# Cross-attention kernel in raw Bass: rescheduling of the context-magnitude spread in the shared job bank of PSUM, and the PE waits on added residuals

A Trainium2 kernel in raw Bass, reviewed for correctness before it was run.

## The reference

~~~python
import numpy as np
import jax
import jax.numpy as jnp
def _softmax(x, axis=-1):
    return jax.nn.softmax(x, axis=axis)
def _gelu(x):
    return jax.nn.gelu(x, approximate=True)
def _silu(x):
    return jax.nn.silu(x)
def _sigmoid(x):
    return jax.nn.sigmoid(x)
def _layernorm(x, axis=-1, eps=1e-05):
    m = jnp.mean(x, axis=axis, keepdims=True)
    v = jnp.var(x, axis=axis, keepdims=True)
    return (x - m) / jnp.sqrt(v + eps)
def _scatter_add(tgt, idx, src, axis=0):
    return tgt.at[idx].add(src)
def _segment_sum(src, seg, n):
    return jax.ops.segment_sum(src, seg, n)
kernel_name = 'mk_xattn_seq_d1_seqx_r8_e6c2ed'
def setup_inputs(seed: int=0):
    np.random.seed(seed)
    _w = jnp.asarray
    def _rec_inputs():
        import jax
        import jax.numpy as jnp
        _rk = jax.random.key(seed)
        x = -0.0002928 + 1 * jax.random.normal(jax.random.fold_in(_rk, 1), (16, 100, 128), jnp.float32)
        _lenS = 100 - jax.random.randint(jax.random.fold_in(_rk, 7), (16,), 0, max(1, 100 // 4) + 1, jnp.int32)
        _lenS2 = 1444 - jax.random.randint(jax.random.fold_in(_rk, 8), (16,), 0, max(1, 1444 // 4) + 1, jnp.int32)
        _ctx_1024P = jax.random.normal(jax.random.fold_in(_rk, 11), (16, 16, 128), jnp.float32)
        _ctx_1024c = jax.random.dirichlet(jax.random.fold_in(_rk, 511), 0.3 * jnp.ones((16,), jnp.float32), (16, 1444))
        _ctx_1024t = jnp.einsum('bsk,bkd->bsd', _ctx_1024c, _ctx_1024P)
        _ctx_1024t = _ctx_1024t * jax.lax.rsqrt(jnp.mean(jnp.square(_ctx_1024t)) + 1e-12) * 0.953939
        ctx_1024 = -1.39393e-06 + 0.999914 * (_ctx_1024t + 0.3 * jax.random.normal(jax.random.fold_in(_rk, 611), (16, 1444, 128), jnp.float32))
        return (x, ctx_1024)
    x, ctx_1024 = _rec_inputs()
    def _L0_xattn_setup():
        import jax, jax.numpy as jnp
        import numpy as np
        B, L, D_E = (2, 256, 128)
        H, D_Q = (16, 64)
        EPS = 1e-05
        key = jax.random.key(seed)
        ks = jax.random.split(key, 12)
        s_in = 1.0 / np.sqrt(D_E)
        s_mid = 1.0 / np.sqrt(H * D_Q)
        return {'pre_q': jax.random.normal(ks[0], (B, L, D_E), jnp.float32), 'pre_k': jax.random.normal(ks[1], (B, L, D_E), jnp.float32), 'Wq': jax.random.normal(ks[2], (D_E, H * D_Q), jnp.float32) * s_in, 'bq': jnp.zeros((H * D_Q,), jnp.float32), 'Wk': jax.random.normal(ks[3], (D_E, H * D_Q), jnp.float32) * s_in, 'bk': jnp.zeros((H * D_Q,), jnp.float32), 'Wv': jax.random.normal(ks[4], (D_E, H * D_Q), jnp.float32) * s_in, 'bv': jnp.zeros((H * D_Q,), jnp.float32), 'Wo': jax.random.normal(ks[5], (H * D_Q, D_E), jnp.float32) * s_mid, 'bo': jnp.zeros((D_E,), jnp.float32), 'gamma': jnp.ones((D_E,), jnp.float32), 'beta': jnp.zeros((D_E,), jnp.float32)}
    _L0_xattn_all = _L0_xattn_setup()
    _L0_xattn_in = {k: v for k, v in _L0_xattn_all.items() if k in ('Wq', 'bq', 'Wk', 'bk', 'Wv', 'bv', 'Wo', 'bo', 'gamma', 'beta')}
    del _L0_xattn_all
    return {'x': x, 'ctx_1024': ctx_1024, 'L0_xattn_Wq': _L0_xattn_in['Wq'], 'L0_xattn_bq': _L0_xattn_in['bq'], 'L0_xattn_Wk': _L0_xattn_in['Wk'], 'L0_xattn_bk': _L0_xattn_in['bk'], 'L0_xattn_Wv': _L0_xattn_in['Wv'], 'L0_xattn_bv': _L0_xattn_in['bv'], 'L0_xattn_Wo': _L0_xattn_in['Wo'], 'L0_xattn_bo': _L0_xattn_in['bo'], 'L0_xattn_gamma': _L0_xattn_in['gamma'], 'L0_xattn_beta': _L0_xattn_in['beta']}
def reference(x, ctx_1024, L0_xattn_Wq, L0_xattn_bq, L0_xattn_Wk, L0_xattn_bk, L0_xattn_Wv, L0_xattn_bv, L0_xattn_Wo, L0_xattn_bo, L0_xattn_gamma, L0_xattn_beta):
    import jax
    import jax.numpy as jnp
    def _L0_xattn_ref(pre_q, pre_k, Wq, bq, Wk, bk, Wv, bv, Wo, bo, gamma, beta):
        import jax, jax.numpy as jnp
        import numpy as np
        B, L, D_E = (2, 256, 128)
        H, D_Q = (16, 64)
        EPS = 1e-05
        b, ql, _ = pre_q.shape
        kl = pre_k.shape[1]
        q = (pre_q @ Wq + bq).reshape(b, ql, H, D_Q)
        k = (pre_k @ Wk + bk).reshape(b, kl, H, D_Q)
        v = (pre_k @ Wv + bv).reshape(b, kl, H, D_Q)
        scores = jnp.einsum('bqhd,bkhd->bhqk', q, k) / jnp.sqrt(jnp.float32(D_Q))
        attn = jax.nn.softmax(scores, axis=-1)
        ctx = jnp.einsum('bhqk,bkhd->bqhd', attn, v).reshape(b, ql, H * D_Q)
        out = ctx @ Wo + bo
        x = pre_q + out
        mu = jnp.mean(x, axis=-1, keepdims=True)
        var = jnp.mean(jnp.square(x - mu), axis=-1, keepdims=True)
        return (x - mu) * jax.lax.rsqrt(var + EPS) * gamma + beta
    x = _L0_xattn_ref(x, ctx_1024, L0_xattn_Wq, L0_xattn_bq, L0_xattn_Wk, L0_xattn_bk, L0_xattn_Wv, L0_xattn_bv, L0_xattn_Wo, L0_xattn_bo, L0_xattn_gamma, L0_xattn_beta)
    return x
_drawn_inputs = setup_inputs
def setup_inputs(seed=0):
    import zlib
    import numpy as np
    out = dict(_drawn_inputs(seed))
    spreads = {'L0_xattn_bq': (0.0, 0.417),
     'L0_xattn_bk': (0.0, 0.8),
     'L0_xattn_bv': (0.0, 0.1),
     'L0_xattn_bo': (0.0, 0.1),
     'L0_xattn_gamma': (1.0, 0.2),
     'L0_xattn_beta': (0.0, 0.1)}
    factors = {}
    for name, (base, spread) in spreads.items():
        noise = np.random.default_rng([zlib.crc32(name.encode()), seed]).standard_normal(out[name].shape)
        drawn = base * np.exp(spread * noise) if base else spread * noise
        out[name] = jnp.asarray(drawn.astype(out[name].dtype))
    for name, factor in factors.items():
        out[name] = (out[name] * factor).astype(out[name].dtype)
    return out
~~~

## The kernel before

This version failed with a data race:

~~~text
PsumBankConflict: PSUM bank conflict (core 0): DVE READ(ps) and the earlier PE WRITE(ps) both use PSUM bank 7, partitions 0-31, and nothing orders them: the earlier instruction is PE instruction #763 and engine DVE is only synchronized with PE instructions through #737. Two engines may not access one 2048-byte PSUM bank within the same 32-partition quadrant at the same time, reads included and whether or not their bytes overlap (here partitions 0-127 on PE and 0-99 on DVE): the bank is one single-ported RAM per partition and the hardware does not arbitrate. On trn2 the NEFF runs to completion and NRT reports TRAINIUM_NC_ERROR_TYPE_PSUM_COLLISION (NRT_EXEC_COMPLETED_WITH_ERR, code 1004), a colliding read can return corrupted data and a colliding Activation or DVE write is mostly dropped; measured for every pairing of a PE write, an Activation read or write and a DVE read or write in one block, clean across quadrants and across banks. Order the two with a semaphore wait, or put them on different banks. (neuron-cc's scheduler fences such pairs, in a pass concourse does not run; Tile serializes the accesses to each PSUM bank.)
Prior Instruction I-2636 :  PE Matmult wait:S[identity_over_range_ready]>=2 out=[dt.float32@ps_set+3840:[[4096, 128], [1, 128]]] in=[dt.float32@ident_part_set+128:[[256, 128], [1, 128]], dt.float32@c_max_set+4:[[5, 128], [0, 128]]] start_tensor_calc=True stop_tensor_calc=True tile_size=(128, 128) tile_position=(0, 0)  update:S[context_max_spread]++1
[cut]
~~~

Parts that the change does not touch are left out, as marked.

~~~python
from contextlib import ExitStack
import concourse.bass as bass
from concourse import mybir
ALU = mybir.AluOpType
ACT = mybir.ActivationFunctionType
AX = mybir.AxisListType
F32 = mybir.dt.float32
F16 = mybir.dt.float16
P = 128
HEAD_DIM = 64
EPS = 1e-5
C_RANGE = 2.0 ** 5
C_SUM_RANGE = 2.0 ** 12
AX_RANGE = 2.0 ** 14
O_PART = 2.0 ** -5
P_RANGE = 2.0 ** 14
C_LEAST = 1e-30
NEVER = -1e30
def cross_attention_kernel(nc, x, ctx_in, Wq, bq, Wk, bk, Wv, bv, Wo, bo, gamma, beta, out):
    B, QL, D = x.shape
    KL = ctx_in.shape[1]
    H = Wq.shape[1] // HEAD_DIM
    D_H = H * HEAD_DIM
    PAIRS = H // 2
    ROWS = H * QL
    KT = -(-KL // P)
    KTAIL = KL - (KT - 1) * P
    assert 3 * KTAIL <= P and B % 2 == 0
    WHOLE, HALF = divmod(ROWS, P)
    assert HALF == P // 2 and WHOLE % 2 == 0
    IN_PAIR = 2 * WHOLE + 1
    MIXED = WHOLE
    UNITS = WHOLE + 1
    RESULTS = WHOLE // 2 + 1
    N = IN_PAIR * (B // 2)
    KEYW = 482
    LASTW = KL - 2 * KEYW
    SCOREW = 3 * KEYW
    LAG = 4
    FIRST_PARTS = 2
    PTS = 3
    FIRST_TILES = 9
    LOS = 3
    LOADS = 6
    TG = 4
    NT = KT // TG
    HG = 4
    NG = H // HG
    XG = 4
    NX = B // XG
    RING = 8
    P32S = 2
    UNSCALES = 4
    SCALE = float(HEAD_DIM) ** -0.5
    G_AT = 1
    G_AT_FIRST = 4
    LOAD_AT = 1
    STORE_AT = 2
    CHI_AT = (4, 6, 7)
    FIN_AT = 6
    SUM_AT = (5, 8)
    TOTAL_AT = 9
    SUMS = 2
    CT_HI_AT = 7
    CT_LO_AT = 8
    CT_LO_AT_FIRST = 9
    ROWS_AT = 9
    BACK_AT = 10
    TOP_AT = 10
    TOP_AT_FIRST = 11
    def first_tile(b):
        return IN_PAIR * (b // 2) + MIXED * (b % 2)
    def last_tile(b):
        return first_tile(b) + WHOLE
    def segments(n):
        pair, i = divmod(n, IN_PAIR)
        if i < MIXED:
            return ((2 * pair, P * i, P, 0),)
        if i == MIXED:
            return ((2 * pair, P * WHOLE, HALF, 0), (2 * pair + 1, 0, HALF, HALF))
        return ((2 * pair + 1, HALF + P * (i - MIXED - 1), P, 0),)
    def unit(n):
        pair, i = divmod(n, IN_PAIR)
        u, place = divmod(i, 2) if i < MIXED else (MIXED // 2, 0) if i == MIXED else divmod(i + 1, 2)
        return UNITS * pair + u, place
    def tiles_of(u):
        pair, j = divmod(u, UNITS)
        first = IN_PAIR * pair + 2 * j - (1 if j > MIXED // 2 else 0)
        return (first,) if j == MIXED // 2 else (first, first + 1)
    def results_of(u):
        tiles = tiles_of(u)
        if len(tiles) == 1:
            return segments(tiles[0])
        b, row, rows, at = segments(tiles[0])[0]
        return ((b, row, 2 * P, 0),)
    def results_before(u):
        pair, j = divmod(u, UNITS)
        return 2 * RESULTS * pair + j + (1 if j > MIXED // 2 else 0)
    def window(n):
        pair, i = divmod(n, IN_PAIR)
        return (2 * pair, i) if i < MIXED else (2 * pair + 1, i - MIXED)
    def halves(n):
        return 16 * (n // 2 + 1)
    def results_taken(b, rows):
        for u in range(unit(first_tile(b))[0], unit(last_tile(b))[0] + 1):
            for i, (owner, row, count, at) in enumerate(results_of(u)):
                if owner == b and row + count >= rows:
                    return results_before(u) + i + 1
    def in_parts(b):
        return FIRST_PARTS <= b < B - 1
    def turns(n):
        return 16 * (n // LOS + 1)
    with ExitStack() as es:
        def sb(name, shape, dt=F32):
            return es.enter_context(nc.sbuf_tensor(name, shape, dt))
        def sem(name):
            return es.enter_context(nc.semaphore(name))
        sb("pad_to_256_bytes", [P, 32])
        p_hi = sb("p_hi", [P, 2, KT * P], F16)
        p_lo = sb("p_lo", [P, LOS, KT * P], F16)
        pt_hi = sb("pt_hi", [P, PTS, 2, KT - 1, P], F16)
        pt_lo = sb("pt_lo", [P, PTS, 2, KT, P], F16)
        c_hi = sb("c_hi", [P, 2, KT, D], F16)
        c_lo = sb("c_lo", [P, 2, KT, D], F16)
        ct_hi = sb("ct_hi", [P, 2, KT * P], F16)
        ct_lo = sb("ct_lo", [P, 2, KT * P], F16)
        c_raw = sb("c_raw", [P, 2, KT, D])
        ident = sb("ident", [P, P])
        ident_part = sb("ident_part", [P, 2, P])
        early_sb = sb("early_sb", [P, 4, PAIRS, P])
        w_t = [early_sb[:, i] for i in range(3)]
        bv_wide = early_sb[:, 3]
        a16 = early_sb[:, 0:2].rearrange("p i c e -> p (i c e)").bitcast(F16).rearrange(
            "p (h i d) -> p h i d", i=2, d=P)
        x16 = early_sb[:, 2:4].rearrange("p i c e -> p (i c e)").bitcast(F16)[:, 0:2 * B * QL].rearrange(
            "p (b i q) -> p b i q", i=2, q=QL)
        late_sb = sb("late_sb", [P, PAIRS, P])
        wo_sb = late_sb
        z, zn, zg, y = [late_sb[0:QL, 2 * i:2 * i + 2, :] for i in range(4)]
        bv_sb = sb("bv_sb", [P, PAIRS])
        ax_parts = sb("ax_parts", [P, 2, NG])
        ax_max = sb("ax_max", [P, 2])
        ax_top = sb("ax_top", [P, 2])
        ax_un = sb("ax_un", [P, 2])
        ax_scale = sb("ax_scale", [P, 2])
        g_un = sb("g_un", [P, 1])
        rows_sb = sb("rows_sb", [1, 3, P])
        ones_row = sb("ones_row", [1, P])
        table = sb("table", [P, 1])
        x_sb = sb("x_sb", [QL, B, D])
        xT = sb("xT", [P, B, QL])
        a_sb = sb("a_sb", [P, H, P])
        m_sb = sb("m_sb", [P, H, P])
        m16 = a_sb[:, :, :].rearrange("p h e -> p (h e)").bitcast(F16).rearrange("p (h i e) -> p h i e", i=2, e=P)
        o16 = xT[:, :, :].rearrange("p b q -> p (b q)").bitcast(F16).rearrange("p (i r) -> p i r", i=2)
        m_parts = sb("m_parts", [P, 2])
        m_max = sb("m_max", [P, 1])
        m_top = sb("m_top", [P, 1])
        m_un = sb("m_un", [P, 1])
        m_scale = sb("m_scale", [P, 1])
        fin_un = sb("fin_un", [P, 2])
        gb_sb = sb("gb_sb", [P, H])
        gb_b = sb("gb_b", [P, 2, H])
        g_un_b = sb("g_un_b", [P, 2])
        rows_b = sb("rows_b", [P, 3, P])
# ... lines 166 to 189 left out
        ps = es.enter_context(nc.psum_tensor("ps", [P, 8, 512], F32))
        O_BANK, JOB_BANK = 6, 7
# ... lines 192 to 266 left out
        s_bk = sem("projected_rows_turned_back")
        s_z = sem("residual_added")
        s_st = sem("stats_ready")
        s_ag = sem("mean_var_ready")
# ... lines 271 to 276 left out
        J_A, J_X, J_B = 4, 6, 7
        J_G = J_B + 2
        J_V0, J_V1, J_M0, J_M1, J_M2, J_M3, J_X1, J_X2, J_X3, J_R = range(J_G + NG, J_G + NG + 10)
        N_PRO = J_R + 1
        J_M = (J_M0, J_M1, J_M2, J_M3)
        A_JOBS = (J_A, J_A + 1, J_B, J_B + 1)
        BANKS = {J_X: 0, J_B: O_BANK, J_B + 1: JOB_BANK, J_G: 1, J_G + 1: 2, J_G + 2: 3, J_G + 3: 4,
                 J_V0: O_BANK, J_V1: O_BANK, J_M2: O_BANK, J_M3: O_BANK}
        BY_SCALAR = [1, 3, J_A + 1, J_X, J_B, J_B + 1, J_V0, J_V1, J_M2]
        BY_VECTOR = [k for k in range(N_PRO) if k not in BY_SCALAR]
        ONCE = {0: (J_V0,), 1: (J_V1, J_M0), 2: (J_M1, J_M2), 3: (J_M3,), 8: (J_X1,), 9: (J_X2,), 10: (J_X3,), 17: (J_R,)}
        FIRST_TOP = 3
        X_SUM_AT = (9, 10)
        AX_TOTAL_AT = 11
        AX_AT = 12
        A16_AT = 13
        X16_AT = 18
        M_SUM_AT = (24, 25)
        M_TOTAL_AT = 27
        MTOP_AT = IN_PAIR + TOP_AT
        M16_AT = MTOP_AT + 1
        RESIDUALS = 2
        WARM_UP = 12
        SUM_ORDER = [("context", 1, 0), ("context", 1, 1), ("a", 0, 0), ("a", 0, 1)]
# ... lines 301 to 407 left out
        def _(pe):
# ... lines 409 to 523 left out
                    transpose_weights(2, 0 if k == J_V0 else 1, k)
                elif k in J_M:
                    emptied(pe, J_V0 if k in (J_M0, J_M1) else J_V1)
                    pe.wait_ge(s_wo, 16)
                    head_products(w_t[2], wo_sb, J_M.index(k), k)
                elif k == J_R:
                    bias_rows(k)
                else:
                    transpose_x(1 + (J_X1, J_X2, J_X3).index(k), k).then_inc(s_fill, 1)
            def scores(n):
                bank = 3 * (n % 2)
                for b, row, rows, at in segments(n):
                    if n == first_tile(b):
                        pe.wait_ge(s_cth[b % 2], 16 * (b // 2 + 1))
                    g = (row + rows - 1) // (HG * QL)
                    if b == 0 and g == 0:
                        pe.wait_ge(s_gf, 1)
                    elif row == 0 or g > (row - 1) // (HG * QL):
                        pe.wait_ge(s_gs, NG * b + g)
                if n > 1:
                    pe.wait_ge(s_exp, n - 1)
                else:
                    pe.wait_ge(s_never, n + 1)
                for part in range(3):
                    for k in range(3):
                        a, e = KEYW * k, min(KEYW * k + KEYW, KL)
                        for b, row, rows, at in segments(n):
                            if part == 2 and k == 0 and n == first_tile(b):
                                pe.wait_ge(s_ctl[b % 2], 16 * (b // 2 + 1))
                            g = (g_hi, g_lo, g_hi)[part][:, b % 2, row:row + rows]
                            ct = (ct_hi, ct_hi, ct_lo)[part][:, b % 2, a:e]
                            mm = pe.matmul(ps[at:at + rows, bank + k, 0:e - a], g, ct, start=(part == 0), stop=(part == 2))
                mm.then_inc(s_sc, 1)
            def weigh_hi(u, tiles, first):
                if first and u > 0:
                    pe.wait_ge(s_ot, results_before(u))
                for n in tiles_of(u):
                    pe.wait_ge(s_th[n % 2], halves(n))
                for b, row, rows, at in results_of(u):
                    if first and tiles_of(u)[0] == first_tile(b):
                        pe.wait_ge(s_chl, b + 1)
                    weigh_part(u, b, rows, at, [(c, pt_hi, t) for t in tiles for c in (c_hi, c_lo)], first, False)
            def weigh_lo(u):
                for n in tiles_of(u):
                    pe.wait_ge(s_tl[n % LOS], turns(n))
                for b, row, rows, at in results_of(u):
                    weigh_part(u, b, rows, at, [(c_hi, pt_lo, t) for t in range(KT - 1)] + [(c_tail, pt_lo, KT - 1)],
                               False, True).then_inc(s_pv, 1)
            def weigh_mixed(u):
                n, = tiles_of(u)
                pe.wait_ge(s_ot, results_before(u))
                for b, row, rows, at in results_of(u):
                    if n == first_tile(b):
                        pe.wait_ge(s_chl, b + 1)
                    pe.wait_ge(s_th[n % 2], halves(n))
                    weigh_part(u, b, rows, at, [(c, pt_hi, t) for t in range(KT - 1) for c in (c_hi, c_lo)], True, False)
                    pe.wait_ge(s_tl[n % LOS], turns(n))
                    weigh_part(u, b, rows, at, [(c_hi, pt_lo, t) for t in range(KT - 1)] + [(c_tail, pt_lo, KT - 1)],
                               False, True).then_inc(s_pv, 1)
            def weigh_part(u, b, rows, at, products, first, last):
                out_t = ps[:, O_BANK, at:at + rows]
                for i, (c, pt, t) in enumerate(products):
                    weights = c_tail[:, b % 2, :] if c is c_tail else c[:, b % 2, t, :]
                    moving = pt[:, u % PTS, 0, t, at:at + rows] if rows < P else pt[:, u % PTS, :, t, :]
                    mm = pe.matmul(out_t if rows < P else split(out_t, 2, P), weights, moving, start=(first and i == 0),
                                   stop=(last and i == len(products) - 1))
                return mm
            def weigh(n):
                if 0 <= n - LAG < N:
                    u, place = unit(n - LAG)
                    if len(tiles_of(u)) == 1:
                        weigh_mixed(u)
                    elif place == 0:
                        weigh_hi(u, range(FIRST_TILES), True)
                if 0 <= n - LAG - 1 < N:
                    u, place = unit(n - LAG - 1)
                    if len(tiles_of(u)) == 2 and place == 0:
                        weigh_hi(u, range(FIRST_TILES, KT - 1), False)
                        weigh_lo(u)
            def job(n):
                w, r = window(n)
                bank = ps[:, JOB_BANK, :]
                for k in ONCE.get(n, ()):
                    once(k)
                if n == FIRST_TOP:
                    emptied(pe, J_M1)
                    spread_context_max(bank, 1)
                b, g = w + 1, r - (G_AT if w else G_AT_FIRST)
                if 0 <= g < NG and b < B:
                    if g > 0:
                        pe.wait_ge(s_gv, NG * (b - 1) + g)
                    elif b == 2:
                        pe.wait_ge(s_axa, 1)
                    else:
                        pe.wait_ge(s_us, b + 1)
                        if b > 2:
                            pe.wait_ge(s_z, b - 2)
                    if b < 3:
                        project_queries(bank, b, g).then_inc(s_gj, 1)
                    else:
                        if b == 3 and g == 0:
                            pe.wait_ge(s_16, NG + NX)
                        project_queries_16(bank, b, g).then_inc(s_gj, 1)
                g = r - FIN_AT
                if 0 <= g < NG and w > 0:
                    if g == 0:
                        if w == 1:
                            emptied(pe, J_R)
                            for k in J_M:
                                emptied(pe, k)
                        if b < B:
                            pe.wait_ge(s_gv, NG * b)
                        else:
                            pe.wait_ge(s_z, B - 2)
                        if in_parts(w - 1):
                            pe.wait_ge(s_ml, NG)
                        else:
                            pe.wait_ge(s_ot, RESULTS * w)
                    if in_parts(w - 1):
                        pe.wait_ge(s_os, NG * (w - 1 - FIRST_PARTS) + g + 1)
                        mm = project_out_16(bank, range(HG * g, HG * (g + 1)))
                    else:
                        mm = project_out(bank, (w - 1) % 2, range(HG * g, HG * (g + 1)))
                    if g == NG - 1:
                        mm.then_inc(s_fin, 1)
                if r == BACK_AT and w > 0 and in_parts(w - 1):
                    pe.wait_ge(s_of, w - FIRST_PARTS)
                    pe.transpose(bank[0:QL, P:2 * P], out_t[:, (w - 1) % 2, :], ident[:, :]).then_inc(s_bk, 1)
                if r == (TOP_AT if w else TOP_AT_FIRST) and w + 2 < B:
                    if w == 0:
                        emptied(pe, J_X3)
                    if n == MTOP_AT:
                        pe.wait_ge(s_mc, 1)
                        pe.matmul(bank[:, 3 * P:4 * P], spread(m_max[:, :]), ident[:, :], start=True, stop=True).then_inc(s_mt, 1)
                    spread_context_max(bank, w + 2)
                if n == AX_AT:
                    pe.wait_ge(s_us, 3)
                    spread_ax_max(bank)
            def heads_in(u):
                return sum(rows for v in range(u) for b, row, rows, at in results_of(v) if b == B - 1) // QL
            def project_last(done, u):
                pe.wait_ge(s_ot, results_before(u))
                project_out(ps[:, JOB_BANK, :], (B - 1) % 2, range(done, heads_in(u)))
                return heads_in(u)
            for n in range(N + 2):
                if n < N:
                    if n == 0:
                        for k in (J_X, J_G, J_G + 1):
                            emptied(pe, k)
                    if n == 1:
                        for k in (J_A + 1, J_G + 2, J_G + 3):
                            emptied(pe, k)
                    scores(n)
                if n == LAG:
                    emptied(pe, J_M3)
                weigh(n)
                if n < N:
                    job(n)
            last = unit(N - 1)[0]
            pe.wait_ge(s_z, B - 1)
            done = project_last(0, last - 1)
            weigh_hi(last, range(KT - 1), True)
            done = project_last(done, last)
            weigh_lo(last)
            pe.wait_ge(s_ot, 2 * RESULTS * (B // 2))
            project_out(ps[:, JOB_BANK, :], (B - 1) % 2, range(done, H)).then_inc(s_fin, 1)
        def empty_prologue(eng, k, s_done, copy, scaled):
            eng.wait_ge(s_fill, k + 1)
            bank = job_bank(k)
            if k < J_A:
                last = copy(w_t[k % 2][:, 4 * (k // 2):4 * (k // 2) + 4, :], split(bank, 4, P))
            elif k in A_JOBS:
                last = scaled(a_sb[:, every_other(A_JOBS.index(k)), :], split(bank, HG, P), SCALE)
            elif k == J_X:
                last = copy(xT[:, 0:XG, :], split(bank, XG, QL))
            elif k in (J_V0, J_V1):
                half = 0 if k == J_V0 else 4
                last = copy(w_t[2][:, half:half + 4, :], split(bank, 4, P))
            elif k == J_R:
                last = copy(rows_b[:, :, :], split(bank, 3, P))
            elif k in J_M:
                last = scaled(m_sb[:, every_other(J_M.index(k)), :], split(bank, HG, P), 1.0 / P_RANGE)
            else:
                g = 1 + (J_X1, J_X2, J_X3).index(k)
                last = copy(xT[:, XG * g:XG * g + XG, :], split(bank, XG, QL))
            last.then_inc(s_done, 1)
        def finish_rows(eng, b):
            par = b % 2
            eng.wait_ge(s_rd, b + 1)
            eng.tensor_scalar(zn[:, par, :], z[:, par, :], mv[:, par, 0:1], rstd[:, par:par + 1], ALU.subtract,
                              ALU.mult).then_inc(s_zn, 1)
            eng.wait_ge(s_zn, b + 1)
            eng.tensor_tensor(zg[:, par, :], zn[:, par, :], rows_b[0:QL, 1, :], ALU.mult).then_inc(s_zg, 1)
            eng.wait_ge(s_zg, b + 1)
            if b > 1:
                eng.wait_ge(s_out[par], 16 * (b // 2))
            eng.tensor_tensor(y[:, par, :], zg[:, par, :], rows_b[0:QL, 2, :], ALU.add).then_inc(s_y, 1)
        def query_columns(g):
            return slice(HG * QL * g, HG * QL * (g + 1))
        def query_group(g):
            return g_raw[:, HG * g:HG * g + HG, :].rearrange("p h q -> p (h q)")
        @block.vector
        def _(dve):
            scaled = lambda o, i, by: dve.tensor_scalar(o, i, by, None, ALU.mult)
            def empty(k):
                empty_prologue(dve, k, s_evd, dve.tensor_copy, scaled)
            dve.memset(bq_pairs[:, :, :], 0.0).then_inc(s_bqz, 1)
            dve.memset(mhalf[:, :], -0.5)
            dve.memset(c_max[:, NT:NT + 1], C_LEAST).then_inc(s_cleast, 1)
            dve.memset(p_lo[:, :, KL + 2 * KTAIL:KT * P], 0.0)
            dve.memset(ax_parts[:, :, :], 0.0).then_inc(s_axz, 1)
            dve.memset(ones_row[:, :], 1.0).then_inc(s_const, 1)
            def context_max(g):
                if g == 0:
                    dve.wait_ge(s_c[0], context_landed(0))
                dve.tensor_reduce(c_max[:, g:g + 1], c_raw[:, 0, TG * g:TG * g + TG, :].rearrange("p t d -> p (t d)"),
                                  AX.X, ALU.max, apply_absolute_value=True).then_inc(s_am, 1)
                if g == NT - 1:
                    dve.wait_ge(s_cleast, 1)
                    dve.wait_ge(s_am, NT)
                    dve.tensor_reduce(c_max[:, NT + 1:NT + 2], c_max[:, 0:NT + 1], AX.X, ALU.max).then_inc(s_cm, 1)
            def context_total(b):
                dve.wait_ge(s_sum, summed("context", b, SUMS - 1))
                dve.wait_ge(s_top, b)
                dve.tensor_reduce(c_max[:, NT + 1:NT + 2], c_max[:, NT - SUMS:NT + 1], AX.X, ALU.add).then_inc(s_cm, 1)
            def context_scale(b, bank):
# ... lines 750 to 752 left out
                if b >= UNSCALES:
                    dve.wait_ge(s_z, b - UNSCALES + 1)
                    dve.wait_ge(s_ot, RESULTS * (b - UNSCALES + 1))
                un = unscale[:, b % UNSCALES:b % UNSCALES + 1]
# ... lines 757 to 782 left out
                if g == 1:
                    dve.memset(ps[:, 2, LASTW:KEYW], NEVER).then_inc(s_never, 1)
                    dve.wait_ge(s_part, 1)
                    dve.tensor_tensor(g_lo[:, 0, query_columns(0)], query_group(0), g_hi[:, 0, query_columns(0)],
                                      ALU.subtract).then_inc(s_gf, 1)
            emptied(dve, J_A + 1)
            dve.memset(ps[:, 5, LASTW:KEYW], NEVER).then_inc(s_never, 1)
            def parts_scale():
                dve.wait_ge(s_axt, 1)
                dve.tensor_reduce(ax_top[:, :], split(ps[:, JOB_BANK, :], 2, P), AX.X, ALU.max).then_inc(s_axa, 1)
                dve.wait_ge(s_axa, 1)
                dve.tensor_scalar(ax_un[:, :], ax_top[:, :], C_LEAST, 1.0 / AX_RANGE, ALU.max, ALU.mult).then_inc(s_axu, 1)
                dve.wait_ge(s_axu, 1)
                dve.tensor_tensor(g_un[:, :], ax_un[:, 0:1], ax_un[:, 1:2], ALU.mult).then_inc(s_axs, 1)
                dve.reciprocal(ax_scale[:, :], ax_un[:, :]).then_inc(s_axs, 1)
            def m_parts_scale():
                dve.wait_ge(s_mt, 1)
                dve.tensor_reduce(m_top[:, :], ps[:, JOB_BANK, 3 * P:4 * P], AX.X, ALU.max).then_inc(s_ma, 1)
                dve.wait_ge(s_ma, 1)
                dve.tensor_scalar(m_un[:, :], m_top[:, :], C_LEAST, 1.0 / AX_RANGE, ALU.max, ALU.mult).then_inc(s_mu, 1)
                dve.wait_ge(s_mu, 1)
                dve.reciprocal(m_scale[:, :], m_un[:, :]).then_inc(s_ms, 1)
            def row_max(n):
                bank = 3 * (n % 2)
                dve.wait_ge(s_sc, n + 1)
                dve.tensor_reduce(nmax[:, n % RING:n % RING + 1], ps[:, bank:bank + 3, 0:KEYW], AX.XY, ALU.max,
                                  negate=True).then_inc(s_nm, 1)
            def row_inverse(n):
                i = n % RING
                dve.wait_ge(s_exp, n + 1)
                dve.tensor_scalar(rsum[:, i:i + 1], psums[:, i:i + 1], 1.0 / P_RANGE, None, ALU.mult).then_inc(s_rs, 1)
                dve.wait_ge(s_rs, n + 1)
                dve.reciprocal(rinv[:, i:i + 1], rsum[:, i:i + 1]).then_inc(s_ri, 1)
            def lo_part(n):
                par, i = n % 2, n % RING
                dve.wait_ge(s_hi, n + 1)
                if n >= LOS:
                    dve.wait_ge(s_tl[n % LOS], turns(n - LOS))
                dve.scalar_tensor_tensor(out=p_lo[:, n % LOS, 0:KL], in0=p32[:, n % P32S, 0:KL], scalar=rinv[:, i:i + 1],
                                         in1=p_hi[:, par, 0:KL], op0=ALU.mult, op1=ALU.subtract).then_inc(s_lo, 1)
            def take_queries(b, g):
                dve.wait_ge(s_gj, NG * (b - 1) + g + 1)
                dve.wait_ge(s_gsc, b + 1)
                dve.wait_ge(s_gs, NG * (b - 1) + g)
                copy_queries(b, g, ps[:, JOB_BANK, :]).then_inc(s_gv, 1)
            def take_rows(b):
                par = b % 2
                if in_parts(b):
                    dve.wait_ge(s_bk, b - FIRST_PARTS + 1)
                    at = P
                else:
                    dve.wait_ge(s_fin, b + 1)
                    at = 0
                dve.wait_ge(s_xres, b // RESIDUALS + 1)
                if b > 1:
                    dve.wait_ge(s_y, b - 1)
                dve.tensor_tensor(z[:, par, :], ps[0:QL, JOB_BANK, at:at + D], x_sb[:, b, :], ALU.add).then_inc(s_z, 1)
                dve.wait_ge(s_z, b + 1)
                dve.bn_stats(stats[:, par, :], z[:, par, :]).then_inc(s_st, 1)
                dve.wait_ge(s_st, b + 1)
                dve.bn_aggr(mv[:, par, :], stats[:, par, :]).then_inc(s_ag, 1)
            for n in range(N + 1):
                if n < N:
                    row_max(n)
                if n < LAG:
                    for k in ONCE.get(n, ()):
                        if k in BY_VECTOR:
                            empty(k)
                if n == FIRST_TOP - 2:
                    context_total(1)
                if n >= 1:
                    lo_part(n - 1)
                if n == N:
                    break
                w, r = window(n)
                if r == TOTAL_AT and w + 2 < B:
                    context_total(w + 2)
                if n == AX_TOTAL_AT:
                    dve.wait_ge(s_sum, summed("x", 0, 1))
                    dve.tensor_reduce(ax_max[:, :], ax_parts[:, :, :], AX.X, ALU.add).then_inc(s_axc, 1)
                if n == M_TOTAL_AT:
                    dve.wait_ge(s_sum, summed("m", 0, 1))
                    dve.tensor_reduce(m_max[:, :], m_parts[:, :], AX.X, ALU.add).then_inc(s_mc, 1)
                row_inverse(n)
                if w > 0 and r == (BACK_AT if in_parts(w - 1) else ROWS_AT):
                    take_rows(w - 1)
                if n >= LAG:
                    for k in ONCE.get(n, ()):
                        if k in BY_VECTOR:
                            empty(k)
                if n == FIRST_TOP:
                    context_scale(1, ps[:, JOB_BANK, :])
                g = r - (G_AT if w else G_AT_FIRST)
                if 0 <= g < NG and w + 1 < B:
                    take_queries(w + 1, g)
                if r == (TOP_AT if w else TOP_AT_FIRST) and w + 2 < B:
                    context_scale(w + 2, ps[:, JOB_BANK, :])
                if n == AX_AT:
                    parts_scale()
                if n == MTOP_AT:
                    m_parts_scale()
            take_rows(B - 1)
            finish_rows(dve, B - 1)
        @block.scalar
        def _(act):
            for half in range(2):
                cols = slice(half * D_H // 2, (half + 1) * D_H // 2)
                act.dma_start(w_raw[1][:, cols], Wk[:, cols]).then_inc(s_w[1][half], 16)
            act.wait_ge(s_bqz, 1)
            for i in range(2):
                rows = slice(HEAD_DIM * i, HEAD_DIM * i + HEAD_DIM)
                act.dma_start(bq_pairs[rows, :, i:i + 1], bq.rearrange("(c i p o) -> i p c o", i=2, p=HEAD_DIM, o=1)[i],
                              allow_slow_non_contiguous=True).then_inc(s_bq, 16)
            act.wait_ge(s_ident, 1)
            act.activation(table[:, :], ident[:, 0:1], ACT.Exp)
            scaled = lambda o, i, by: act.mul(o, i, by)
            def empty(k):
                empty_prologue(act, k, s_eva, act.copy, scaled)
            def context_hi(b, g):
                if g == 0:
                    act.wait_ge(s_al, b + 1)
                    if b > 1:
                        act.wait_ge(s_pv, RESULTS * (b - 1))
                tiles = slice(TG * g, TG * g + TG)
                act.activation(c_hi[:, b % 2, tiles, :], c_raw[:, b % 2, tiles, :], ACT.Copy,
                               scale=alpha[:, b % 2:b % 2 + 1]).then_inc(s_chi, 1)
            for k in (1, 3, J_A + 1, J_X):
                empty(k)
            act.activation(gb_sb[:, :], job_bank(J_X)[:, XG * QL:XG * QL + H], ACT.Copy, scale=SCALE).then_inc(s_gb, 1)
            for g in range(NT):
                context_hi(0, g)
            empty(J_B)
            empty(J_B + 1)
            for g in range(NG):
                emptied(act, J_G + g)
                act.copy(g_hi[:, 0, query_columns(g)], query_group(g)).then_inc(s_part, 1)
            def magnitudes(place, rows, data, total):
                if place > 1:
                    act.wait_ge(s_sum, place - 1)
                act.activation(unused[0:rows, 0:data.shape[1]], data, ACT.Abs, accum_out=total).then_inc(s_sum, 1)
            def context_sum(b, i):
                if i == 0:
                    act.wait_ge(s_c[b % 2], context_landed(b))
                    act.wait_ge(s_cm, b)
                tiles = slice(KT // SUMS * i, KT // SUMS * (i + 1))
                magnitudes(summed("context", b, i), P, c_raw[:, b % 2, tiles, :].rearrange("p t d -> p (t d)"),
                           c_max[:, NT - SUMS + i:NT - SUMS + i + 1])
            def a_sum(i):
                act.wait_ge(s_axz, 1)
                for k in A_JOBS:
                    emptied(act, k)
                magnitudes(summed("a", 0, i), P, a_sb[:, H // 2 * i:H // 2 * (i + 1), :].rearrange("p h d -> p (h d)"),
                           ax_parts[:, 0, i:i + 1])
            def x_sum(i):
                act.wait_ge(s_x[1], 16)
                act.wait_ge(s_axz, 1)
                magnitudes(summed("x", 0, i), QL, x_sb[:, B // 2 * i:B // 2 * (i + 1), :].rearrange("p b d -> p (b d)"),
                           ax_parts[0:QL, 1, i:i + 1])
            def m_sum(i):
                for k in J_M:
                    emptied(act, k)
                magnitudes(summed("m", 0, i), P, m_sb[:, H // 2 * i:H // 2 * (i + 1), :].rearrange("p h e -> p (h e)"),
                           m_parts[:, i:i + 1])
            def exponentials(n):
                i, bank = n % RING, 3 * (n % 2)
                act.wait_ge(s_nm, n + 1)
                if n >= P32S:
                    act.wait_ge(s_lo, n - P32S + 1)
                    act.wait_ge(s_pt, n - P32S + 1)
                act.activation(p32[:, n % P32S, :].rearrange("p (k w) -> p k w", w=KEYW), ps[:, bank:bank + 3, 0:KEYW],
                               ACT.Exp, bias=nmax[:, i:i + 1], accum_out=psums[:, i:i + 1]).then_inc(s_exp, 1)
            def hi_part(n):
                par, i = n % 2, n % RING
                act.wait_ge(s_ri, n + 1)
                if n > 1:
                    act.wait_ge(s_th[par], halves(n - 2))
                act.activation(p_hi[:, par, 0:KL], p32[:, n % P32S, 0:KL], ACT.Copy, scale=rinv[:, i:i + 1]).then_inc(s_hi, 1)
            def hi_tail(n):
                par, i = n % 2, n % RING
                if n >= LOS:
                    act.wait_ge(s_tl[n % LOS], turns(n - LOS))
                tail = p32[:, n % P32S, (KT - 1) * P:KL].unsqueeze(1).to_broadcast([P, 2, KTAIL])
                act.activation(p_lo[:, n % LOS, KL:KL + 2 * KTAIL].rearrange("p (i k) -> p i k", i=2), tail, ACT.Copy,
                               scale=rinv[:, i:i + 1]).then_inc(s_pt, 1)
            def columns_out(b):
                act.wait_ge(s_fin, b + 1)
                act.wait_ge(s_fu, b - FIRST_PARTS + 1)
                act.activation(out_t[:, b % 2, :], ps[:, JOB_BANK, 0:QL], ACT.Copy,
                               scale=fin_un[:, b % 2:b % 2 + 1]).then_inc(s_of, 1)
            def take_result(u):
                for i, (b, row, rows, at) in enumerate(results_of(u)):
# ... lines 974 to 1036 left out
        def _(pool):
# ... lines 1038 to 1075 left out
            def output_scale(b):
                pool.wait_ge(s_mu, 1)
                if b > FIRST_PARTS + 1:
                    pool.wait_ge(s_z, b - 1)
                pool.tensor_scalar(fin_un[:, b % 2:b % 2 + 1], unscale[:, b % UNSCALES:b % UNSCALES + 1], m_un[:, :], 1.0 / O_PART,
                                   ALU.mult, ALU.mult).then_inc(s_fu, 1)
# ... lines 1082 to 1180 left out
_INS = ['x', 'ctx_1024', 'L0_xattn_Wq', 'L0_xattn_bq', 'L0_xattn_Wk', 'L0_xattn_bk', 'L0_xattn_Wv', 'L0_xattn_bv',
        'L0_xattn_Wo', 'L0_xattn_bo', 'L0_xattn_gamma', 'L0_xattn_beta']
_OUTS = [((16, 100, 128), 'float32')]
def kernel(**inputs):
# ... lines 1185 to 1190 left out
    for name in _INS:
        a = _np.ascontiguousarray(inputs[name])
        arrays[f"in_{name}_dram"] = a
        args.append(nc.dram_tensor(f"in_{name}_dram", a.shape, _mybir.dt.from_np(a.dtype), kind="ExternalInput").ap())
    for i, (shape, dtype) in enumerate(_OUTS):
        dt = _mybir.dt.from_np(_np.dtype(dtype))
        args.append(nc.dram_tensor(f"out_{i}_dram", shape, dt, kind="ExternalOutput").ap())
# ... lines 1198 to 1202 left out
~~~

## The change

PSUM bank 7 carries, in turn, the query projections, the output projection with its transposed rows, and the spread of the next context's magnitude. The change puts the spread in trip 11 of every window. PE now waits on `s_z` for the window's own rows just before the spread, so the residual add has read the bank before it is written again. The older `s_z` wait ahead of the query projection is then redundant and is dropped, and one constant `TOP_AT` serves the first window as well.

~~~diff
--- before.py
+++ after.py
@@ -65,10 +65,9 @@
     CT_LO_AT = 8
     CT_LO_AT_FIRST = 9
     ROWS_AT = 9
     BACK_AT = 10
-    TOP_AT = 10
-    TOP_AT_FIRST = 11
+    TOP_AT = 11
     def first_tile(b):
         return IN_PAIR * (b // 2) + MIXED * (b % 2)
     def last_tile(b):
         return first_tile(b) + WHOLE
@@ -615,10 +614,8 @@
                     elif b == 2:
                         pe.wait_ge(s_axa, 1)
                     else:
                         pe.wait_ge(s_us, b + 1)
-                        if b > 2:
-                            pe.wait_ge(s_z, b - 2)
                     if b < 3:
                         project_queries(bank, b, g).then_inc(s_gj, 1)
                     else:
                         if b == 3 and g == 0:
@@ -648,10 +645,12 @@
                         mm.then_inc(s_fin, 1)
                 if r == BACK_AT and w > 0 and in_parts(w - 1):
                     pe.wait_ge(s_of, w - FIRST_PARTS)
                     pe.transpose(bank[0:QL, P:2 * P], out_t[:, (w - 1) % 2, :], ident[:, :]).then_inc(s_bk, 1)
-                if r == (TOP_AT if w else TOP_AT_FIRST) and w + 2 < B:
-                    if w == 0:
+                if r == TOP_AT and w + 2 < B:
+                    if w > 0:
+                        pe.wait_ge(s_z, w)
+                    else:
                         emptied(pe, J_X3)
                     if n == MTOP_AT:
                         pe.wait_ge(s_mc, 1)
                         pe.matmul(bank[:, 3 * P:4 * P], spread(m_max[:, :]), ident[:, :], start=True, stop=True).then_inc(s_mt, 1)
@@ -874,9 +873,9 @@
                     context_scale(1, ps[:, JOB_BANK, :])
                 g = r - (G_AT if w else G_AT_FIRST)
                 if 0 <= g < NG and w + 1 < B:
                     take_queries(w + 1, g)
-                if r == (TOP_AT if w else TOP_AT_FIRST) and w + 2 < B:
+                if r == TOP_AT and w + 2 < B:
                     context_scale(w + 2, ps[:, JOB_BANK, :])
                 if n == AX_AT:
                     parts_scale()
                 if n == MTOP_AT:
~~~

## The check

The check is the build for the chip, then a run in the instruction-level simulator with its race detector on. The run must end, and the outputs must be finite and agree with the reference within bounds. The ways it can end:

A. it passes
B. a data race: two accesses to the same memory (SBUF, PSUM or DRAM) that nothing orders, a PSUM bank conflict among them
C. a semaphore race: a wait that different increments can meet, or an increment or clear that is not ordered with a wait and can change what the wait sees
D. deadlock or hang: instructions wait on each other for ever, whether the build finds the cycle, the simulator stops, or the run times out
E. NaN or inf turns up in an output or on the way
F. wrong values: finite, but they differ from the reference by more than the check allows
G. a read of memory that was never written or still holds another tile's data, or an access out of bounds
H. the build refuses the kernel: no space, an operand or instruction that the hardware rules do not allow, or a check of the builder such as low-precision accumulation
I. the chip stops the program with an error

## The review, before the run

Sizes: N = 200 trips and `IN_PAIR` = 25. Even windows have 12 trips (r = 0..11) and odd windows have 13, so `TOP_AT = 11` exists in both.

**The reported conflict.** In window 1, DVE runs `context_total(3)` at r = 9 before `take_rows(0)`. PE could therefore spread at r = 10 while the rows were still being read. PE now has `pe.wait_ge(s_z, w)`, and `take_rows(w-1)` raises `s_z` to w. That happens at r = 9 for w = 1 and 2, and at r = 10 from w = 3 on. Both precede r = 11, so the conflict is closed.

**Deadlock.** `take_rows` needs `s_fin` (PE, r = 9) or `s_bk` (PE, r = 10). Neither comes after the new wait, so there is no cycle in the code shown.

**The removed wait.** For b = w+1 > 2 it asked for `s_z >= w-1`. The spread in window w-1 now waits for exactly that, and it runs whenever w-1 > 0 and w+1 < B. The last windows are covered too: window 14 by the spread in window 13, window 15 by `pe.wait_ge(s_z, B - 2)`, and the tail by `s_z >= B-1`.

**Other bank 7 orders.**
- Queries to output projection: `s_gv >= NG*b`. Safe.
- `columns_out` to the transpose: `s_of`. Safe.
- `context_scale(w+2)` to the next queries: `s_us >= b+1`. Safe if, as the name suggests, the bank read precedes that increment.
- `parts_scale` at trip 12: the b == 2 queries wait on `s_axa`. Safe.
- `c_max`: `context_total` waits on `s_top`. Safe.

**The doubtful place: `m_parts_scale`.** `MTOP_AT = IN_PAIR + TOP_AT` moves from 35 to 36 (window 2, r = 11). PE and DVE still agree on the trip. DVE reads `ps[:, JOB_BANK, 3 * P:4 * P]` at the end of its trip 36, after `context_scale(4)`.

The next PE write to bank 7 is `project_queries_16(bank, 4, 0)` at n = 38 (window 3, r = 1). Window 2 is even, so only two trips separate them. No visible PE wait names `s_ma`, `s_mu` or `s_ms` before this write. The waits on the way are:
- `s_us >= 5` is raised by `context_scale(4)`, which precedes the m reduce in DVE order. It does not cover the reduce.
- `scores(38)` waits for `s_exp >= 37`, so exp(36) and hence `row_max(36)` are done. That is the start of DVE trip 36. `row_max(37)`, the first instruction after the m reduce and its self-waits, is implied only by `scores(39)`.
- `weigh(38)` waits on the DMA transposes of tiles 33 and 34, which need `lo_part(34)` from DVE trip 35.
- `weigh(37)` waits for `s_ot >= 18`, the result whose `weigh_lo` ran at PE trip 36. If ScalarE takes it before exp(37), it carries nothing later than `row_inverse(36)`. The ScalarE loop is not shown. Taking it only after exp(37), or after a wait on `s_ms`, would rescue the order.

At the old trip 35 the same chain did cover the read. `row_max(36)` came after it, and `scores(38)` implied `row_max(36)`. The one-trip move removes exactly that cover.

The overlap is real by the detector's rule. PE writes partitions 0-127 of bank 7 and DVE reads the same bank, so disjoint columns do not help. The Trainium skill's PSUM page says two engines on one bank and quadrant collide even at different addresses. A long gap in time would not silence a report based on synchronisation.

**The rest.** `M16_AT` becomes 37, while `s_ml >= NG` is first needed at n = 43, so there is room. Shapes, dtypes and numerics do not change.

Least trusted: the unguarded hand-over from `m_parts_scale` on DVE to the batch-4 query projection on PE.

Chances: A 24%, B 63%, C 2%, D 5%, E 1%, F 3%, G 1%, H 1%, I 0%.

Forecast: B

## The result

The version failed with a data race.

~~~text
PsumBankConflict: PSUM bank conflict (core 0): PE WRITE(ps) and the earlier DVE READ(ps) both use PSUM bank 7, partitions 0-31, and nothing orders them: the earlier instruction is DVE instruction #216 and engine PE is only synchronized with DVE instructions through #214. Two engines may not access one 2048-byte PSUM bank within the same 32-partition quadrant at the same time, reads included and whether or not their bytes overlap (here partitions 0-127 on DVE and 0-127 on PE): the bank is one single-ported RAM per partition and the hardware does not arbitrate. On trn2 the NEFF runs to completion and NRT reports TRAINIUM_NC_ERROR_TYPE_PSUM_COLLISION (NRT_EXEC_COMPLETED_WITH_ERR, code 1004), a colliding read can return corrupted data and a colliding Activation or DVE write is mostly dropped; measured for every pairing of a PE write, an Activation read or write and a DVE read or write in one block, clean across quadrants and across banks. Order the two with a semaphore wait, or put them on different banks. (neuron-cc's scheduler fences such pairs, in a pass concourse does not run; Tile serializes the accesses to each PSUM bank.)
Prior Instruction I-10631 : DVE TensorReduce wait:S[m_max_spread]>=1 out=[dt.float32@m_top_set:[[1, 128], [1, 1]]] in=[dt.float32@ps_set+3968:[[4096, 128], [1, 128]]] op=AluOpType.max axis=AxisListType.X  update:S[m_max]++1
Current Instruction I-3223 :  PE Matmult wait:S[unscale_ready]>=5 out=[dt.float32@ps_set+3584:[[4096, 128], [1, 100]]] in=[dt.float16@early_sb_set+4896:[[8192, 128], [1, 100]], dt.float16@early_sb_set:[[8192, 128], [1, 128]]] start_tensor_calc=True stop_tensor_calc=False tile_size=(128, 128) tile_position=(0, 0) 
~~~

## The repair

A later version passed the same check. Against the failing version:

~~~diff
--- before.py
+++ after.py
@@ -609,18 +609,20 @@
                     spread_context_max(bank, 1)
                 b, g = w + 1, r - (G_AT if w else G_AT_FIRST)
                 if 0 <= g < NG and b < B:
                     if g > 0:
                         pe.wait_ge(s_gv, NG * (b - 1) + g)
                     elif b == 2:
                         pe.wait_ge(s_axa, 1)
                     else:
                         pe.wait_ge(s_us, b + 1)
+                    if g == 0 and b == window(MTOP_AT)[0] + 2:
+                        pe.wait_ge(s_ma, 1)
                     if b < 3:
                         project_queries(bank, b, g).then_inc(s_gj, 1)
                     else:
                         if b == 3 and g == 0:
                             pe.wait_ge(s_16, NG + NX)
                         project_queries_16(bank, b, g).then_inc(s_gj, 1)
                 g = r - FIN_AT
                 if 0 <= g < NG and w > 0:
                     if g == 0:
~~~

## Why

The fault is the move of one DVE read by one trip, with no new wait for it on PE. `MTOP_AT = IN_PAIR + TOP_AT` rises from 35 to 36 when the change sets `TOP_AT = 11`. Trip 36 is window 2, r = 11.

At that trip PE writes the magnitude of `m` into columns `3 * P:4 * P` of the job bank and raises `s_mt`, then spreads the context maximum. DVE, in its own trip 36, runs `context_scale(w + 2, ...)` first and then `m_parts_scale`, whose first instruction is `dve.tensor_reduce(m_top[:, :], ps[:, JOB_BANK, 3 * P:4 * P], ...)`. That is the "Prior Instruction": it waits on `m_max_spread`, reads `ps_set+3968` (7 * 512 + 384) and raises `m_max`.

The "Current Instruction" is the next writer of bank 7. It writes at `ps_set+3584`, the start of bank 7. Its moving operand begins at `early_sb_set+4896` in fp16. `x16` begins at 4096, and 800 = 4 * 2 * 100, so this is batch 4. It is the first matmul of `project_queries_16(bank, 4, 0)`. With w = 3 and `G_AT = 1`, that is trip 25 + 12 + 1 = 38.

Of the printed waits, two bring PE furthest into DVE's order there.
- The matmul waits for `unscale_ready` at 5. Going by the name, `context_scale(4)` raises it; that call comes before the reduce on DVE, so its increment says nothing of the reduce.
- `scores(38)` waits for `s_exp` at 37, which implies `row_max(36)`, the start of DVE trip 36 and again before the reduce.

The tool states the gap in its own terms: the reduce is DVE #216, and PE is synchronised only through #214.

At the old trip 35 the same `scores(38)` wait covered the read, because `row_max(36)` follows everything in DVE trip 35. That is counted from the code. The earlier version stopped at another conflict, so it is not shown by a run.

The removed wait `pe.wait_ge(s_z, b - 2)` is not the cause. For b = 4 it asked for two rows. The second comes from `take_rows(1)`, in DVE trip 34, and the new `pe.wait_ge(s_z, w)` at trip 36 already asks for it.

The repair adds `if g == 0 and b == window(MTOP_AT)[0] + 2:` with `pe.wait_ge(s_ma, 1)`. `window(36)[0]` is 2, so it fires once, at b = 4, g = 0. `s_ma` is raised by the reduce itself, so the wait orders the read before the write. This cures the conflict. It brings no cycle: PE raises `s_mt` at trip 36, before it waits at 38. The `if` is derived from `MTOP_AT`, so it follows that constant into another window, though what it guards is the first query write of the window after, which must still be the next write of the bank. All the added lines belong to this fault, and that version passed.

The messages do not say which DVE instructions #214 and #215 are, and the body of `context_scale` is not fully printed. They also do not say whether the two accesses would have met in time.

## On a chip

Yes, if the two accesses meet: the Trainium skill's PSUM page says a PE write and a VectorE read in one bank and quadrant raise `PSUM_COLLISION`, even at disjoint columns, and the read can return wrong data, which here would spoil `m_top` and the scale made from it. How often they would meet is not shown; PE has most of two trips of work between its spread at trip 36 and this write.

## The review in hindsight

The review was right, in the letter and in the place. The deciding step was to go beyond the conflict that the change addresses and ask what else `TOP_AT` moves. That led to `MTOP_AT` at 36 and to the next writer of bank 7 at trip 38.

It then put each available wait on DVE's order. "It does not cover the reduce" for `s_us >= 5`, together with `row_max(36)` as the start of trip 36, matches the tool's #214 against #216 and the wait printed on the matmul.

It left open that ScalarE's unprinted loop might supply an order through `s_ot`. The run shows that it did not.

One phrase is loose. It calls `row_max(37)` "the first instruction after the m reduce and its self-waits", but a `tensor_scalar` raising `s_mu` and a `reciprocal` raising `s_ms` come between. The review had already noted that no visible PE wait names those semaphores, so the argument stands.

## What to carry to other kernels

When a constant that places one step in a schedule is moved, list every other step derived from it, and for each find again the wait that orders its accesses to a bank before the next access of that bank by another engine. An order that comes through a chain of other stages can vanish with a shift of one trip. An increment says nothing of the instructions behind it on the engine that raises it, so a wait on an earlier step of the same engine proves nothing about a later read. Where a bank is shared, check for each engine that used it that the next user on another engine waits for its last access, most plainly on the semaphore that this access itself raises.
